# A change to a kernel

A Trainium2 kernel in raw Bass. Each change is traced through the code before it is run; then its result is given, and at the end why.

## The inputs

From the reference program:

~~~python
kernel_name = 'mk_recurrent_d1_jaxref_r8_9f6400'
~~~

The reference program's inputs, by name, type and shape:

~~~text
L0_attn_x: float32 [8, 256, 256]
L0_attn_w_dq: float32 [192, 256]
L0_attn_w_uq: float32 [256, 192]
L0_attn_w_dkv: float32 [64, 256]
L0_attn_w_uk: float32 [256, 64]
L0_attn_w_uv: float32 [256, 64]
L0_attn_w_qr: float32 [1024, 192]
L0_attn_w_kr: float32 [1024, 256]
L0_attn_w_out: float32 [256, 256]
L0_ffn_Wq: float32 [256, 256]
L0_ffn_Wk: float32 [256, 256]
L0_ffn_Wv: float32 [256, 256]
L0_ffn_Wo: float32 [256, 256]
L0_ffn_w_ln1: float32 [256]
L0_ffn_w_ln2: float32 [256]
L0_ffn_Wr: float32 [8, 256]
L0_ffn_Wg: float32 [8, 512, 256]
L0_ffn_Wu: float32 [8, 512, 256]
L0_ffn_Wd: float32 [8, 256, 512]
~~~

## The kernel

This version passes the check below. Parts that the changes do not touch are left out, as marked.

~~~python
from contextlib import ExitStack
import numpy as np
import concourse.bass as bass
from concourse import mybir
F32 = mybir.dt.float32
F32R = mybir.dt.float32r
BF16 = mybir.dt.bfloat16
U32 = mybir.dt.uint32
ALU = mybir.AluOpType
ACT = mybir.ActivationFunctionType
AX = mybir.AxisListType
P = 128
B, S, E = 8, 256, 256
H, D, RD = 16, 16, 64
CQ, CKV = 192, 64
NE, FF = 8, 512
T = B * S
TT = T // P
ET = E // P
HW = RD + D
MROW = HW
G = 4
NG = H // G
PADV = 32
# ... lines 25 to 33 left out
BIG = -1e30
BOUND = 1e30
IT = FF // P
TC = 512
NC = T // TC
WG, WU, WD = 0, ET * FF, 2 * ET * FF
WE = WD + IT * E
def wait(engine, semaphore, value):
    if not isinstance(value, int) or value > 0:
        engine.wait_ge(semaphore, value)
def build(nc, x, w_cols, w_dq, w_uqr, w_dkv, w_ukv, w_out, w_o, w_ln1, w_ln2, w_r, w_experts,
          cosines, sines, ident, mask, mask_t, seen_t, experts_iota, out):
    ctx = ExitStack()
    with ctx:
# ... lines 48 to 51 left out
        xn = sb("xn", [P, TT, E])
        s_dram = nc.dram_tensor("mla_branch", (T, E), F32).ap()
        s_view = s_dram.rearrange("(t p) e -> p t e", p=P)
        idf = sb("idf", [P, P])
        ln2 = sb("ln2", [P, ET])
        wr = sb("wr", [P, ET, NE])
# ... lines 58 to 65 left out
        cos_t = sb("cos_t", [P, ET, HW], F32, early)
        sin_t = sb("sin_t", [P, ET, RD], F32, early)
# ... lines 68 to 80 left out
        v1 = sb("v1", [P, 2, H, PADV], F32, early)
        negm1 = sb("negm1", [P, 2, H], F32, early)
        prep = ExitStack()
        mask_f = sb("mask_f", [P, 2, P], F32, prep)
# ... lines 85 to 92 left out
        seen = sb("seen", [P, 1, P], F32, late)
# ... lines 94 to 99 left out
        v2 = sb("v2", [P, 2, H, PADV], F32, late)
        ex = sb("ex", [P, 2 * G, 3 * P], F32, late)
        ov = sb("ov", [P, NG, S], F32, late)
# ... lines 103 to 106 left out
        negm2 = sb("negm2", [P, 2, H], F32, late)
# ... lines 108 to 118 left out
        lg = sb("lg", [P, TT, NE], F32, moe)
        mx = sb("mx", [P, TT, NE], F32, moe)
        ix = sb("ix", [P, TT, NE], U32, moe)
        ixf = sb("ixf", [P, TT, 2], F32, moe)
        iot = sb("iot", [P, TT, NE], F32, moe)
        gate = sb("gate", [P, 4, TT], F32, moe)
        pick = sb("pick", [P, 2, TT, NE], F32, moe)
        cw = sb("cw", [P, NE, TT], F32, moe)
# ... lines 127 to 130 left out
        xr = sb("xr", [P, TT, E], F32, moe)
        s_tok = sb("s_tok", [P, TT, E], F32, moe)
        gl = sb("gl", [P, 4, E], F32, moe)
# ... lines 134 to 138 left out
        s_k = sem("constants_loaded")
        s_x = [sem("x_first_half_loaded"), sem("x_second_half_loaded")]
# ... lines 141 to 171 left out
        st1 = sem("mla_scores_t")
        ex1 = sem("mla_exp")
        exm1 = sem("mla_exp_masked")
        pv1 = sem("mla_pv")
        ov1 = sem("mla_heads_kept")
# ... lines 177 to 182 left out
        sd = sem("mla_out_kept")
# ... lines 184 to 192 left out
        mx2 = sem("mha_max")
        mtr2 = sem("mha_max_transposed")
        mte2 = sem("mha_max_kept")
        md2 = sem("mha_max_row")
        st2 = sem("mha_scores_t")
        ex2 = sem("mha_exp")
        pv2 = sem("mha_pv")
        ov2 = sem("mha_heads_kept")
# ... lines 201 to 203 left out
        fb2 = sem("mha_heads_back")
        of2 = sem("mha_heads_back_kept")
        o2 = sem("mha_out")
        x2d = sem("ffn_residual")
# ... lines 208 to 232 left out
        yd = sem("y_added")
        iotd = sem("iota_loaded")
        xrd = sem("x_again")
        gld = sem("ffn_silu")
        mud = sem("branches_multiplied")
        fin = sem("result_ready")
        s_out = sem("stored")
        last = B - 1
        N_DIRECT = 2 * ET
        N_COMB = ET * (NG + 1)
        EARLY = TT - 2
        ROUTED = (slice(0, EARLY), slice(EARLY, TT))
        def normalised(t):
            return nc.vector.tensor_scalar(xn[:, t, :], xn[:, t, :], mv[:, t, 0:1], rstd[:, t:t + 1],
                                           ALU.subtract, ALU.mult)
# ... lines 248 to 250 left out
            return w[:, m, KC:VC].rearrange("p (h c) -> p h c", h=H)[:, :, 0:RD]
        block = ctx.enter_context(nc.Block())
        @block.sync
        def _(sp):
            for dst, src in ((w_dq_raw[0:P, 0, :], w_dq[0:P, :]), (w_dq_raw[0:CQ - P, 1, :], w_dq[P:CQ, :]),
# ... lines 256 to 261 stand in the diff
            for dst, src in ((ln2[:, :], w_ln2),
                             (wr[:, :, :], w_r.rearrange("(m p) n -> p m n", p=P)),
                             (wo1[:, :, :], w_out.rearrange("(m p) e -> p m e", p=P)),
                             (wo2[:, :, :], w_o.rearrange("(m p) e -> p m e", p=P))):
                sp.dma_start(dst, src).then_inc(s_c, 16)
            def row1(b):
                sp.wait_ge(mte1, b + 1)
                sp.dma_start(qt[MROW:MROW + 1, :, :], mt[:, :].bitcast(F32)).then_inc(md1, 16)
            def row2(b):
                sp.wait_ge(mte2, b + 1)
                for e in range(2):
                    r = ST * e + MROW2
                    sp.dma_start(qt2[r:r + 1, e:H:2, :].bitcast(F32),
                                 mt[e * H // 2:(e + 1) * H // 2, :].bitcast(F32)).then_inc(md2, 16)
            def store_s(b):
                sp.wait_ge(sd, b + 1)
                sp.dma_start(s_view[:, bass.ds(2 * b, 2), :], s_b[:, :, :]).then_inc(sst, 16)
            with sp.Fori(0, last) as b:
# ... lines 280 to 284 left out
            def load(e, s):
                sp.dma_start(raw[:, s, :], w_experts[e, :, :]).then_inc(rawd[s], 16)
            sp.wait_ge(pv1, NG * B)
            load(0, 0)
            sp.dma_start(iot[:, :, :], experts_iota).then_inc(iotd, 16)
            load(1, 1)
            store_s(last)
            sp.wait_ge(x2d, B)
            sp.wait_ge(sst, 16 * B)
            sp.dma_start(xr[:, :, :], x.rearrange("(t p) e -> p t e", p=P)).then_inc(xrd, 16)
            sp.dma_start(s_tok[:, :, :], s_view).then_inc(xrd, 16)
            with sp.Fori(0, NE // 2 - 1) as i:
                for s in range(2):
                    sp.wait_ge(weld, 2 * i + s + 1)
                    sp.dma_start(raw[:, s, :],
# ... lines 300 to 309 stand in the diff
            nc.gpsimd.memset(tok[:, :, :, RD:P], 0.0)
            nc.gpsimd.memset(v1[:, :, :, :], 0.0)
            nc.gpsimd.memset(v2[:, :, :, :], 0.0)
            nc.gpsimd.memset(ks[:, :, :, :].bitcast(F32), 0.0)
            nc.gpsimd.memset(qs[:, :, :, :].bitcast(F32), 0.0).then_inc(clear, 1)
            pool.wait_ge(clear, 1)
            nc.gpsimd.memset(v1[:, :, :, V1:V1 + 1], 1.0)
            nc.gpsimd.memset(v2[:, :, :, V1:V1 + 1], 1.0)
# ... lines 318 to 324 left out
            def rope_sums(b):
                for n in range(2 * 2 * NG):
                    wait(pool, roped, 16 * b + n + 1)
                    t = tok[:, n % 4, :, 0:RD]
                    nc.gpsimd.tensor_tensor(t, t, swp[:, n % 2, :, :], ALU.add).then_inc(tokd, 1)
            rope_sums(0)
            with pool.Fori(1, B) as b:
                rope_sums(b)
            for k, t in enumerate(ROUTED):
# ... lines 334 to 343 left out
        def _(pe):
# ... lines 345 to 348 left out
            for m in range(ET):
                cols = slice(m * P, (m + 1) * P)
                for c in range(NG + 1):
                    if w >= 8:
                        pe.wait_ge(combl, w - 7)
                    if c < NG:
# ... lines 355 to 362 left out
            def proj(o, c0, n, tt):
                t = slice(tt * P, (tt + 1) * P)
# ... lines 365 to 370 left out
            def max_t(b, negm, mx, mtr):
                wait(pe, mx, 16 * b + H)
                for t in range(2):
                    i = nc.tensor.transpose(ps[2][0:H, t * P:(t + 1) * P], negm[:, t, :], idf[:, :])
                i.then_inc(mtr, 1)
            def project_heads(b, ov_, fa, on_, fb, of_, wo, od):
                def to_tokens():
                    wait(pe, ov_, NG * b + NG)
                    for tt in range(2):
                        for g in range(NG):
                            i = nc.tensor.transpose(ps[6 + tt][:, g * P:(g + 1) * P],
                                                    ov[:, g, tt * P:(tt + 1) * P], idf[:, :])
                    i.then_inc(fa, 1)
                def back():
                    wait(pe, on_, b + 1)
                    for e in range(ET):
                        for tt in range(2):
                            a = otk[:, tt, :, :].rearrange("p h c -> p (h c)")[:, e * P:(e + 1) * P]
                            i = nc.tensor.transpose(ps[6][:, (2 * e + tt) * P:(2 * e + tt + 1) * P], a, idf[:, :])
                    i.then_inc(fb, 1)
                def project():
# ... lines 392 to 397 left out
                return to_tokens, back, project
            def close1(b):
                return project_heads(b, ov1, fa1, on1, fb1, of1, wo1, o1)
            def close2(b):
                return project_heads(b, ov2, fa2, on2, fb2, of2, wo2, o2)
            def transpose_x(b):
                wait(pe, t2e, 8 * b)
                wait(pe, xbd, b + 1)
                for e in range(ET):
                    for tt in range(2):
                        i = nc.tensor.transpose(ps[0][:, (2 * e + tt) * P:(2 * e + tt + 1) * P],
                                                xb[:, tt, e * P:(e + 1) * P], idf[:, :])
                i.then_inc(tr0, 1)
            def stage_p1(b, after):
                wait(pe, v2d, b)
                wait(pe, xtld, b + 1)
                def step_proj(i):
                    tt, c = i // 9, i % 9
                    if i >= 2:
                        j = i - 2
                        if j % 9 == 8:
                            wait(pe, v1d, 2 * b + j // 9 + 1)
                        else:
                            wait(pe, roped, 16 * b + 8 * (j // 9) + j % 9 + 1)
                    if c < 8:
                        c0 = (QC, KC)[c % 2] + (c // 2) * CH
                        proj(ps[i % 2][:, 0:CH], c0, CH, tt).then_inc(p1d, 1)
                    else:
                        proj(ps[i % 2][:, 0:H * D], VC, H * D, tt).then_inc(p1d, 1)
                def step_tr(i, n):
                    wait(pe, tokd, 16 * b + n + 1)
                    if n == 0:
                        wait(pe, mte2, b)
                    if n >= 2:
                        wait(pe, qke, 16 * b + n - 1)
                    for j in range(G):
                        t = nc.tensor.transpose(ps[2 + n % 2][:, j * P:(j + 1) * P], tok[:, n % 4, j, :],
                                                idf[:, :])
                    t.then_inc(tr1, 1)
                order(step_proj, step_tr, after)
# ... lines 438 to 447 left out
            def stage_p2(b, after):
                max_t(b, negm1, mx1, mtr1)
                for u in range(8):
                    if u == 1:
                        wait(pe, mte1, b + 1)
                    if u % 4 == 0:
                        wait(pe, s2d, 4 * b + u // 2 + 2)
                    if u >= 3:
                        wait(pe, t2e, 8 * b + u - 2)
                        if (u - 3) % 2 == 0:
                            wait(pe, t2o, 4 * b + (u - 3) // 2 + 1)
                    a = (qs, ks)[u % 2][:, u // 4, :, :].rearrange("p h c -> p (h c)").bitcast(F32)
                    for j in range(4):
                        p0 = (4 * (u // 2 % 2) + j) * P
                        i = nc.tensor.transpose(bank2(u)[:, j * P:(j + 1) * P], a[:, p0:p0 + P], idf[:, :])
                    i.then_inc(tr2, 1)
                    after.get(u, lambda: None)()
# ... lines 465 to 481 left out
            def max2(b):
                def head(h):
                    if h == 0:
                        wait(pe, t2e, 8 * b + 8)
                        wait(pe, t2o, 4 * b + 4)
                    if h >= 2:
                        wait(pe, mx2, 16 * b + h - 1)
                    raw_scores(ps[2 + h % 2], qt2[:, h, :], kt2[:, h // 2, :]).then_inc(m2d, 1)
                return head
            def heads(b, scores_t, st, ex_, exm, pv, ov_, v, before_h0, before_pv0, max_head, after):
                before_h0()
                def values(g):
                    wait(pe, exm, 16 * b + G * (g + 1))
                    if g == 0:
                        before_pv0()
                    if g >= 2:
                        wait(pe, ov_, NG * b + g - 1)
                    for k, (o0, e0, n) in enumerate(((0, P, S), (P, 0, P))):
                        for j in range(G):
                            h = G * g + j
                            i = mm(ps[6 + g % 2][PADV * j:PADV * (j + 1), o0:o0 + n], v[:, k, h, :],
                                   ex[:, h % (2 * G), e0:e0 + n], k == 0, k == 1, tile_position=(0, PADV * j))
                    i.then_inc(pv, 1)
                for h in range(H):
                    if h >= 2:
                        wait(pe, ex_, 16 * b + h - 1)
                    scores_t(h, ps[4 + h % 2]).then_inc(st, 1)
                    max_head(h)
# ... lines 510 to 516 stand in the diff
            def scores2(h, o):
                mm(o[:, 0:2 * P], kt2[:, h // 2, P:S], qt2[:, h, :], True, False)
                mm(o[:, P:2 * P], idb[:, :], maskb[:, 1, :], False, True)
                mm(o[:, 2 * P:4 * P], kt2[:, h // 2, 0:P], qt2[:, h, :], True, False)
                return mm(o[:, 2 * P:3 * P], idb[:, :], maskb[:, 1, :], False, True)
            def stage_t1(b, after):
                def before_h0():
# ... lines 524 to 536 stand in the diff
            pe.wait_ge(cast, 2)
            pe.wait_ge(combl, N_COMB)
            pe.wait_ge(wdone, ET)
            def next_mha(b):
                return {2: lambda: project_v2(b), 5: lambda: project_qk2(b, 1)}
            def batch(b, first, more):
# ... lines 543 to 560 stand in the diff
                        if h < EARLY:
                            route_transpose(h)
# ... lines 563 to 569 stand in the diff
                wait(pe, xb2d, t + 1)
                if t == 0:
                    wait(pe, mte2, B)
                    wait(pe, t2e, 8 * B)
                    wait(pe, v2d, B)
                if t < EARLY:
                    wait(pe, lgk, t - 3)
                for e in range(ET):
                    i = nc.tensor.transpose(route_bank(t)[:, e * P:(e + 1) * P], xb2[:, t % 2, e * P:(e + 1) * P],
                                            idf[:, :])
                i.then_inc(tr3, 1)
            def route_logits(t):
                wait(pe, ytd, t + 1)
                for e in range(ET):
                    i = mm(route_bank(t)[:, E:E + NE], yt[:, t % 2, e, :], wr[:, e, :], e == 0, e == ET - 1)
                i.then_inc(lgd, 1)
            transpose_x(0)
            stage_p1(0, {17: lambda: project_qk2(0, 0)})
# ... lines 588 to 591 left out
            with pe.Fori(1, last) as b:
                batch(b, False, True)
            batch(last, False, False)
            def gate_up(e, s, c, it):
                n = 16 * e + 4 * c + it
                pe.wait_ge(weld, e + 1)
                for w0, bank, done, free in ((WG, 0, gd, sgd), (WU, 2, ud, hfd)):
                    wait(pe, free, n - 1)
                    k = 0
                    for wt, xt in ((weh, x2h), (wel, x2h), (weh, x2l)):
                        for m in range(ET):
                            a = wt[:, s, w0 + m * FF + it * P:w0 + m * FF + (it + 1) * P]
                            i = mm(ps[bank + it % 2][:, :], a, xt[:, m, bass.ds(c * TC, TC)], k == 0, k == 5)
                            k += 1
                    i.then_inc(done, 1)
            def down(e, s, c, it):
                n = 16 * e + 4 * c + it
                pe.wait_ge(hld, n + 1)
                if it == 0:
                    wait(pe, yd, 4 * e + c)
                for t in range(TC // P):
                    o = ps[4 + t // 2][:, (t % 2) * E:(t % 2 + 1) * E]
                    for k, (a, m) in enumerate(((hh, weh), (hh, wel), (hl, weh))):
                        i = mm(o, a[:, it % 2, t * P:(t + 1) * P], m[:, s, WD + it * E:WD + (it + 1) * E],
                               it == 0 and k == 0 and t % 2 == 0, it == IT - 1 and k == 2)
                i.then_inc(dd, 1)
            def expert(e, s, first, final):
                def chunk(c, nxt, after):
                    for it in range(1, IT):
                        gate_up(e, s, c, it)
                        down(e, s, c, it - 1)
                        after.get(it, lambda: None)()
                    nxt()
                    down(e, s, c, IT - 1)
                if first:
                    def last_transposes():
                        for t in range(EARLY, TT):
                            route_transpose(t)
                    def last_logits():
                        for t in range(EARLY, TT):
                            route_logits(t)
                    chunk(0, lambda: gate_up(e, s, 1, 0), {2: last_transposes, 3: last_logits})
                    pe.wait_ge(x2ld, TT)
                with pe.Fori(1 if first else 0, NC - 1) as c:
                    chunk(c, lambda: gate_up(e, s, c + 1, 0), {})
                chunk(NC - 1, (lambda: None) if final else (lambda: gate_up(e + 1, 1 - s, 0, 0)), {})
            for step in close2(last):
                step()
            pe.wait_ge(x2ld, EARLY)
            pe.wait_ge(lgk, EARLY)
# ... lines 642 to 644 left out
            with pe.Fori(1, NE // 2 - 1) as i:
                for s in range(2):
                    expert(2 * i + s, s, False, False)
            expert(NE - 2, 0, False, False)
            expert(NE - 1, 1, False, True)
        @block.scalar
# ... lines 651 to 663 stand in the diff
                    act.wait_ge(comb, w + 1)
                    o = ps[w % 8]
                    if c < NG:
                        copy(wh[:, m, QC + c * CH:QC + (c + 1) * CH], o[:, 0:CH]).then_inc(combh, 1)
                    else:
                        copy(wh[:, m, KC:VC].rearrange("p (h c) -> p h c", h=H)[:, :, RD:HW],
# ... lines 670 to 679 left out
            act.wait_ge(s_k, 16 * 6)
            copy(idb[:, :], idf[:, :]).then_inc(cast, 1)
            copy(maskb[:, :, :], mask_f[:, :, :]).then_inc(cast, 1)
# ... lines 683 to 686 left out
            def max_t2(b):
                wait(act, mtr2, b + 1)
                wait(act, md1, 16 * b + 16)
                copy(mt[:, :], ps[2][0:H, 0:S]).then_inc(mte2, 1)
            def keep_back(b, fb, of_, od):
                wait(act, fb, b + 1)
                copy(otf[:, :, :].rearrange("p e t -> p (e t)"), ps[6][:, :]).then_inc(of_, 1)
# ... lines 694 to 701 left out
            def stage_p1(b, after):
                if not isinstance(b, int) or b > 0:
                    max_t2(b - 1)
                wait(act, st1, 16 * b)
                wait(act, pv1, NG * b)
                def step_proj(i):
                    if i % 9 == 8:
                        wait(act, p1d, 18 * b + i + 1)
                        copy(v1[:, i // 9, :, 0:D],
                             ps[i % 2][:, 0:H * D].rearrange("p (h c) -> p h c", h=H)).then_inc(v1d, 1)
                def step_tr(i, n):
                    wait(act, tr1, 16 * b + n + 1)
                    g, tt = n % 8 // 2, n // 8
                    copy((qt, kt)[n % 2][:, G * g:G * (g + 1), tt * P:(tt + 1) * P],
                         ps[2 + n % 2][:, :].rearrange("p (h t) -> p h t", h=G)).then_inc(qke, 1)
                order(step_proj, step_tr, after)
            def qk2_high(b, tt):
                wait(act, rbd, b + 1)
                wait(act, p2d, 3 * b + 1 + 2 * tt)
                for a, o in enumerate((qs, ks)):
# ... lines 722 to 724 left out
            def keep_v2(b):
                wait(act, p2d, 3 * b + 2)
                wait(act, pv2, NG * b)
                for tt in range(2):
                    i = nc.scalar.activation(v2[:, tt, :, 0:D],
# ... lines 730 to 732 left out
            def stage_p2(b, after):
                max_t1(b)
                wait(act, st2, 16 * b)
                for u in range(8):
                    wait(act, tr2, 8 * b + u + 1)
                    t = slice(u // 4 * P, (u // 4 + 1) * P)
                    a = bank2(u)[:, :].rearrange("p (h t) -> p h t", h=4)
                    if u % 2 == 0:
                        h0 = 8 * (u // 2 % 2)
                        copy(qt2[0:ST, h0:h0 + 8:2, t], a[0:ST, :, :]).then_inc(t2e, 1)
                    else:
                        copy(kt2[:, 4 * (u // 2 % 2):4 * (u // 2 % 2) + 4, t], a).then_inc(t2e, 1)
                    after.get(u, lambda: None)()
            def exps(b, st, ex_, pv, ov_, pv_before, fa_before, scale, after):
                pv_before()
                def keep(g):
                    if g == 0:
                        fa_before()
                    wait(act, pv, NG * b + g + 1)
                    copy(ov[:, g, :], ps[6 + g % 2][:, 0:S]).then_inc(ov_, 1)
                for h in range(H):
                    g = h // G
                    wait(act, st, 16 * b + h + 1)
                    if h % G == 0 and g >= 2:
                        wait(act, pv, NG * b + g - 1)
                    nc.scalar.activation(ex[:, h % (2 * G), :], ps[4 + h % 2][:, P:4 * P], ACT.Exp,
                                         scale=scale).then_inc(ex_, 1)
                    if h in (9, 13):
                        keep((h - 9) // G)
                    after.get(h, lambda: None)()
                keep(2)
# ... lines 764 to 770 stand in the diff
                exps(b, st1, ex1, pv1, ov1, lambda: wait(act, pv2, NG * b), lambda: wait(act, fa2, b),
                     float(HW) ** -0.5, after)
                if more:
                    stage_p1(b + 1, {4: lambda: keep_back(b, fb1, of1, o1), 14: lambda: rounded(b + 1, 0),
                                     16: lambda: rounded(b + 1, 1)})
                    qk2_high(b + 1, 0)
                    after = {h: lambda h=h: rounded(b + 1, h // 2 + 1) for h in range(2, H - 2, 2)}
# ... lines 778 to 788 stand in the diff
                    keep_back(b, fb2, of2, o2)
            def scaled(t):
                wait(act, tr3, t + 1)
                wait(act, lgd, t - 1)
                wait(act, x2ld, t - 1)
                o = ps[t % 4] if t < EARLY else ps[6 + t % 2]
                for e in range(ET):
                    a = nc.scalar.activation(yt[:, t % 2, e, :], o[:, e * P:(e + 1) * P], ACT.Copy,
                                             scale=ln2[:, e:e + 1])
                a.then_inc(ytd, 1)
            x_high(0)
            act.wait_ge(wdone, N_DIRECT)
            stage_p1(0, {14: lambda: rounded(0, 0), 16: lambda: rounded(0, 1)})
# ... lines 802 to 807 left out
            with act.Fori(1, last) as b:
                batch(b, False, True)
            batch(last, False, False)
            def silu(n, it):
                wait(act, gd, 4 * n + it + 1)
                wait(act, hfd, 4 * n + it - 1)
                nc.scalar.activation(sg[:, it % 2, :], ps[it % 2][:, :], ACT.Silu).then_inc(sgd, 1)
            def silus(n):
                for it in range(IT):
                    silu(n, it)
            for it in range(3):
                silu(0, it)
            for t in range(EARLY, TT):
                scaled(t)
            silu(0, 3)
# ... lines 823 to 834 stand in the diff
                return nc.vector.tensor_copy(o, a)
            def minus(o, a, b):
                return nc.vector.tensor_tensor(o, a, b.bitcast(F32), ALU.subtract)
            for j in range(2):
                dve.wait_ge(s_x[j], 16)
                with dve.Fori(TT // 8 * j, TT // 8 * (j + 1)) as i:
                    for t in range(4):
                        nc.vector.bn_stats(stats[:, bass.ds(4 * i + t, 1), :].rearrange("p o c -> p (o c)"),
                                           xn[:, bass.ds(4 * i + t, 1), :].rearrange("p o e -> p (o e)")
# ... lines 844 to 848 left out
            nc.vector.tensor_scalar(msq[:, :], mv[:, :, 1], EPS, None, ALU.add).then_inc(st_b, 1)
            def products_low(m):
                for c in range(NG + 1):
                    w = (NG + 1) * m + c
                    dve.wait_ge(combh, w + 1)
                    o = ps[w % 8]
                    if c < NG:
                        cs = slice(QC + c * CH, QC + (c + 1) * CH)
                        minus(wl[:, m, cs], o[:, 0:CH], wh[:, m, cs]).then_inc(combl, 1)
                    else:
                        kh, kl = (a[:, m, KC:VC].rearrange("p (h c) -> p h c", h=H)[:, :, RD:HW] for a in (wh, wl))
                        minus(kl, o[:, 0:H * D].rearrange("p (h c) -> p h c", h=H), kh)
                        cs = slice(VC, VC + H * D)
# ... lines 862 to 864 left out
            nc.vector.tensor_tensor(msq[:, :], mv[:, :, 1], rstd[:, :], ALU.mult).then_inc(msd, 1)
            dve.wait_ge(msd, 1)
            nc.vector.tensor_tensor(msq[:, :], msq[:, :], rstd[:, :], ALU.mult).then_inc(msd, 1)
            dve.wait_ge(msd, 2)
            nc.vector.tensor_scalar(msq[:, :], msq[:, :], EPS, None, ALU.add).then_inc(msd, 1)
# ... lines 870 to 876 left out
            def mha_weights_low():
                for m in range(ET):
                    dve.wait_ge(wfh, ET + m + 1)
                    nc.vector.scalar_tensor_tensor(out=wl[:, m, Q2C:WC], in0=w_cols_raw[:, m, H * RD:],
                                                   scalar=ln1[:, m:m + 1], in1=wh[:, m, Q2C:WC].bitcast(F32),
                                                   op0=ALU.mult, op1=ALU.subtract).then_inc(wdone, 1)
            def copy_batch(b):
                wait(dve, tr0, b)
                copy(xb[:, :, :], xn[:, bass.ds(2 * b, 2), :]).then_inc(xbd, 1)
# ... lines 886 to 888 left out
            def close_heads(b, fa, rc, on_, od, keep):
                def normalise():
# ... lines 891 to 896 left out
                    for tt in range(2):
                        a = ps[6 + tt][:, :].rearrange("p (h c) -> p h c", h=H)
                        i = nc.vector.tensor_tensor(otk[:, tt, :, :], a[:, :, 0:D],
                                                    rec[:, tt, :].unsqueeze(2).broadcast_to([P, H, D]), ALU.mult)
                    i.then_inc(on_, 1)
                def kept():
                    wait(dve, od, b + 1)
                    keep(b)
                return normalise, kept
            def keep_s(b):
                wait(dve, sst, 16 * b)
                copy(s_b[:, :, :].rearrange("p t e -> p (t e)"), ps[7][:, :]).then_inc(sd, 1)
            def keep_x2(b):
                a = xn[:, bass.ds(2 * b, 2), :]
                nc.vector.tensor_tensor(a, ps[7][:, :].rearrange("p (t e) -> p t e", t=2), a, ALU.add).then_inc(x2d, 1)
            def close1(b):
                return close_heads(b, fa1, rc1, on1, o1, keep_s)
            def close2(b):
                return close_heads(b, fa2, rc2, on2, o2, keep_x2)
# ... lines 916 to 919 left out
            def stage_p1(b, after):
                for n in range(16):
                    tt = n // 8
                    i = 9 * tt + n % 8
                    wait(dve, p1d, 18 * b + i + 1)
                    wait(dve, tr1, 16 * b + max(n - 3, 0))
                    wait(dve, tokd, 16 * b + max(n - 1, 0))
                    a = ps[i % 2][:, 0:CH].rearrange("p (h c) -> p h c", h=G)
                    nc.vector.tensor_tensor(tok[:, n % 4, :, 0:HW], a,
                                            cos_t[:, tt:tt + 1, :].broadcast_to([P, G, HW]), ALU.mult)
                    sw = a[:, :, 0:RD].rearrange("p h (s d) -> p h s d", s=2)[:, :, ::-1, :]
                    sn = sin_t[:, tt:tt + 1, :].broadcast_to([P, G, RD]).rearrange("p h (s d) -> p h s d", s=2)
                    nc.vector.tensor_tensor(swp[:, n % 2, :, :].rearrange("p h (s d) -> p h s d", s=2), sw, sn,
                                            ALU.mult).then_inc(roped, 1)
                    after.get(n, lambda: None)()
# ... lines 935 to 948 left out
            def causal(b, h):
                wait(dve, ex1, 16 * b + h + 1)
                a = ex[:, h % (2 * G), 0:2 * P].rearrange("p (a q) -> p a q", a=2)
                nc.vector.tensor_tensor(a, a, seen[:, 0:1, :].broadcast_to([P, 2, P]), ALU.min).then_inc(exm1, 1)
            def stage_m2(b, after):
                wait(dve, mtr2, b)
                for h in range(H):
                    maxima(b, h, (h % 2) * (H // 2) + h // 2, negm2, m2d, mx2)
# ... lines 957 to 966 left out
            def split2(b, tt, a):
# ... lines 968 to 971 left out
                nc.vector.scalar_tensor_tensor(
# ... lines 973 to 975 left out
                    op0=ALU.mult, op1=ALU.subtract).then_inc(s2d, 1)
            def odd_heads(b, i):
                wait(dve, tr2, 8 * b + 2 * i + 1)
                t = slice(i // 2 * P, (i // 2 + 1) * P)
# ... lines 980 to 982 left out
            def batch(b, first, more):
                normalise, kept = ((lambda: None),) * 2 if first else close2(b - 1)
                wait(dve, st2, 16 * b)
                odd_heads(b, 0)
                odd_heads(b, 1)
# ... lines 988 to 996 stand in the diff
                    after[7] = lambda: copy_batch(b + 1)
                    after[8] = lambda: copy_rms1(b + 1)
                    after[12] = lambda: x_low(b + 1)
                stage_m2(b, after)
                if more:
                    normalise, kept = close1(b)
                    stage_p1(b + 1, {1: normalise, 7: kept, 12: lambda: rounded(b + 1, 0),
                                     14: lambda: rounded(b + 1, 1)})
                    stage_m1(b + 1, splits(b + 1))
                else:
                    dve.wait_ge(pv1, NG * B)
                    normalise, kept = close1(b)
# ... lines 1009 to 1011 left out
                    for t in range(EARLY):
                        keep_columns(t)
                        keep_logits(t)
                        if t + 2 < EARLY:
                            scale_tokens(t + 2)
                        if t == 4:
                            kept()
            def stats_x2(b):
                dve.wait_ge(x2d, b + 1)
                for t in range(2):
                    nc.vector.bn_stats(stats[:, bass.ds(2 * b + t, 1), :].rearrange("p o c -> p (o c)"),
                                       xn[:, bass.ds(2 * b + t, 1), :].rearrange("p o e -> p (o e)")).then_inc(st_c, 1)
            def mean_squares2(k):
# ... lines 1025 to 1029 left out
                nc.vector.tensor_tensor(msq[:, t], mv[:, t, 0], mv[:, t, 0], ALU.mult).then_inc(ms2, 1)
                dve.wait_ge(ms2, 2 * k + 1)
                nc.vector.scalar_tensor_tensor(out=msq[:, t], in0=msq[:, t], scalar=EPS, in1=mv[:, t, 1],
                                               op0=ALU.add, op1=ALU.add).then_inc(ms2, 1)
            def scale_tokens(t):
                wait(dve, rm2, 1 if t < EARLY else 2)
                wait(dve, tr3, t - 1)
                nc.vector.tensor_scalar(xb2[:, t % 2, :], xn[:, t, :], rstd[:, t:t + 1], None,
                                        ALU.mult).then_inc(xb2d, 1)
            def keep_columns(t):
                wait(dve, ytd, t + 1)
                cs = slice(t * P, (t + 1) * P)
# ... lines 1042 to 1044 left out
            def keep_logits(t):
                wait(dve, lgd, t + 1)
                o = ps[t % 4] if t < EARLY else ps[6 + t % 2]
                copy(lg[:, t, :], o[:, E:E + NE]).then_inc(lgk, 1)
            dve.wait_ge(xnd, 2)
            dve.wait_ge(s_k, 16 * 6)
# ... lines 1051 to 1055 left out
            stage_p1(0, {**later, TT - 2: lambda: rounded(0, 0), TT - 1: lambda: rounded(0, 1)})
# ... lines 1057 to 1061 left out
            with dve.Fori(1, last) as b:
# ... lines 1063 to 1065 left out
            def split_piece(e, s, k):
                cs = slice(k * WE // PIECES, (k + 1) * WE // PIECES)
# ... lines 1068 to 1081 left out
            def gates():
# ... lines 1083 to 1087 left out
                nc.vector.tensor_scalar(gate[:, 0, :], gate[:, 1, :], 1.0, None, ALU.add).then_inc(gch, 1)
# ... lines 1089 to 1091 left out
                nc.vector.tensor_tensor(gate[:, 3, :], gate[:, 1, :], gate[:, 2, :], ALU.mult).then_inc(gch, 1)
                dve.wait_ge(gch, 4)
                dve.wait_ge(iotd, 16)
                for j in range(2):
                    nc.vector.tensor_tensor(pick[:, j, :, :], iot[:, :, :],
                                            ixf[:, :, j:j + 1].broadcast_to([P, TT, NE]), ALU.is_equal).then_inc(gch, 1)
                    dve.wait_ge(gch, 5 + 2 * j)
                    nc.vector.tensor_tensor(pick[:, j, :, :], pick[:, j, :, :],
                                            gate[:, 2 + j, :].unsqueeze(2).broadcast_to([P, TT, NE]),
                                            ALU.mult).then_inc(gch, 1)
                    dve.wait_ge(gch, 6 + 2 * j)
                nc.vector.tensor_tensor(cw[:, :, :].rearrange("p n t -> p t n"), pick[:, 0, :, :], pick[:, 1, :, :],
                                        ALU.add).then_inc(cwd, 1)
                dve.wait_ge(cwd, 1)
            def product(n, it):
                dve.wait_ge(ud, n + 1)
                dve.wait_ge(sgd, n + 1)
                nc.vector.tensor_tensor(hf[:, it % 2, :], ps[2 + it % 2][:, :], sg[:, it % 2, :],
                                        ALU.mult).then_inc(hfd, 1)
                dve.wait_ge(hfd, n + 1)
                copy(hh[:, it % 2, :], hf[:, it % 2, :]).then_inc(hhd, 1)
                dve.wait_ge(hhd, n + 1)
                minus(hl[:, it % 2, :], hf[:, it % 2, :], hh[:, it % 2, :]).then_inc(hld, 1)
            def add_y(e, c):
                dve.wait_ge(dd, 16 * e + 4 * c + 4)
                for t in range(TC // P):
                    a = xn[:, bass.ds(4 * c + t, 1), :].rearrange("p o e -> p (o e)")
                    w_ = cw[:, bass.ds(e, 1), bass.ds(4 * c + t, 1)].rearrange("p a b -> p (a b)")
                    i = nc.vector.scalar_tensor_tensor(out=a, in0=ps[4 + t // 2][:, (t % 2) * E:(t % 2 + 1) * E],
                                                       scalar=w_, in1=a, op0=ALU.mult, op1=ALU.add)
                i.then_inc(yd, 1)
            def expert(e, s, first, final):
                def chunk(c, n, between):
                    for it in range(1, IT):
                        product(n + it, it)
                        between(it - 1)
                    if not (final and isinstance(c, int)):
                        product(n + IT, 0)
                    add_y(e, c)
                    between(IT - 1)
                if not final:
                    c0 = 1 if first else 0
                    chunk(c0, 16 * e + 4 * c0, lambda k: split_piece(e + 1, 1 - s, k))
# ... lines 1135 to 1143 stand in the diff
            for k in range(1, PIECES):
                split_piece(0, 0, k)
            kept()
            stats_x2(last)
            mean_squares2(1)
            product(0, 0)
            for t in range(EARLY, TT):
                scale_tokens(t)
            product(1, 1)
            top_two(range(EARLY))
            product(2, 2)
            for t in range(EARLY, TT):
                keep_columns(t)
            product(3, 3)
            for t in range(EARLY, TT):
                keep_logits(t)
            top_two(range(EARLY, TT))
            gates()
            product(4, 0)
            add_y(0, 0)
            expert(0, 0, True, False)
            expert(1, 1, False, False)
            with dve.Fori(1, NE // 2 - 1) as i:
                for s in range(2):
# ... lines 1168 to 1180 stand in the diff
    def per_head(w, rows):
        return w.reshape(H, rows, w.shape[1])
    w_uqr = np.concatenate([per_head(a["L0_attn_w_qr"], RD), per_head(a["L0_attn_w_uq"], D)], 1).reshape(H * HW, CQ).T
    w_ukv = np.concatenate([a["L0_attn_w_uk"], a["L0_attn_w_uv"]], 0).T
    w_cols = np.concatenate([a["L0_attn_w_kr"], a["L0_ffn_Wq"], a["L0_ffn_Wk"], a["L0_ffn_Wv"]], 0).T
    def lhs(w):
        return w.T.reshape(ET, P, FF).transpose(1, 0, 2).reshape(P, ET * FF)
    experts = np.stack([np.concatenate([
        lhs(a["L0_ffn_Wg"][e]), lhs(a["L0_ffn_Wu"][e]),
        a["L0_ffn_Wd"][e].T.reshape(IT, P, E).transpose(1, 0, 2).reshape(P, IT * E)], 1) for e in range(NE)])
# ... lines 1191 to 1194 left out
    cosines = np.concatenate([c, c, np.ones((S, D), dt)], 1).reshape(2, P, HW).transpose(1, 0, 2)
    sines = np.concatenate([-s, s], 1).reshape(2, P, RD).transpose(1, 0, 2)
    i = np.arange(P)
    mask = np.where(i[None, :] > i[:, None], BIG, 0.0)
    consts = dict(cosines=cosines, sines=sines, ident=np.eye(P), mask=mask, mask_t=mask.T, seen_t=np.where(i[:, None] > i[None, :], 0.0, BOUND),
                  experts_iota=np.broadcast_to(np.arange(NE), (P, TT, NE)))
# ... lines 1201 to 1217 left out
~~~

## The check

Each version is built for the chip and then run in the instruction-level simulator with its race detector on. The run must end, and the outputs must be finite and agree with the reference within bounds. A version can fail by a data race, a semaphore race, a deadlock, NaN or inf, wrong values, a read of memory that it has not written, or a refusal by the build. The simulator fills memory that was never written with NaN and refuses most reads of bytes that still belong to an earlier tile.

## Change 1, to the kernel above

~~~diff
--- before.py
+++ after.py
@@ -256,6 +256,9 @@
                              (w_uqr_raw[0:P, 0, :], w_uqr[0:P, :]), (w_uqr_raw[0:CQ - P, 1, :], w_uqr[P:CQ, :]),
                              (w_dkv_raw[:, :], w_dkv), (w_ukv_raw[:, :], w_ukv)):
                 sp.dma_start(dst, src).then_inc(s_lr, 16)
+            for j in range(2):
+                t = slice(TT // 2 * j, TT // 2 * (j + 1))
+                sp.dma_start(xn[:, t, :], x.rearrange("(t p) e -> p t e", p=P)[:, t, :]).then_inc(s_x[j], 16)
             for dst, src in ((w_cols_raw[:, :, :], w_cols.rearrange("(m p) n -> p m n", p=P)),
                              (ln1[:, :], w_ln1)):
                 sp.dma_start(dst, src).then_inc(s_w, 16)
@@ -300,10 +303,11 @@
                                  w_experts[bass.ds(2 * i + s + 2, 1), :, :].rearrange("o p n -> (o p) n")
                                  ).then_inc(rawd[s], 16)
             o_v = out.rearrange("(t p) e -> p t e", p=P)
-            for j in range(TT // 4):
+            pieces = [slice(4 * j, 4 * j + 4) for j in range(NC - 1)] + [slice(TT - 4, TT - 2), slice(TT - 2, TT)]
+            for j, t in enumerate(pieces):
                 sp.wait_ge(fin, j + 1)
-                sp.dma_start(o_v[:, 4 * j:4 * j + 4, :], xr[:, 4 * j:4 * j + 4, :]).then_inc(s_out, 16)
-            sp.wait_ge(s_out, 16 * (TT // 4))
+                sp.dma_start(o_v[:, t, :], xr[:, t, :]).then_inc(s_out, 16)
+            sp.wait_ge(s_out, 16 * len(pieces))
         @block.gpsimd
         def _(pool):
             nc.gpsimd.memset(mhalf[:, :], -0.5)
@@ -510,7 +514,7 @@
                     if h >= G and h % G == G - 1:
                         values(h // G - 1)
                     after.get(h, lambda: None)()
-                values(NG - 1)
+                return lambda: values(NG - 1)
             def scores1(h, o):
                 mm(o[:, P:2 * P], kt[:, h, P:S], qt[:, h, P:S], True, True)
                 return mm(o[:, 2 * P:4 * P], kt[:, h, 0:P], qt[:, h, :], True, True)
@@ -524,13 +528,14 @@
                     wait(pe, ex2, 16 * b)
                     wait(pe, md1, 16 * b + 16)
                     wait(pe, v1d, 2 * b + 2)
-                heads(b, scores1, st1, ex1, exm1, pv1, ov1, v1, before_h0, lambda: wait(pe, x2d, b), max2(b), after)
+                return heads(b, scores1, st1, ex1, exm1, pv1, ov1, v1, before_h0, lambda: wait(pe, x2d, b), max2(b), after)
             def stage_t2(b, max_head, after):
                 def before_h0():
                     wait(pe, ex1, 16 * b + 16)
                     wait(pe, md2, 32 * b + 32)
                     wait(pe, v2d, b + 1)
-                heads(b, scores2, st2, ex2, ex2, pv2, ov2, v2, before_h0, lambda: wait(pe, sd, b + 1), max_head, after)
+                heads(b, scores2, st2, ex2, ex2, pv2, ov2, v2, before_h0, lambda: wait(pe, sd, b + 1), max_head,
+                      after)()
             pe.wait_ge(s_c, 16 * 4)
             pe.wait_ge(s_k, 16 * 6)
             pe.wait_ge(clear, 2)
@@ -543,18 +548,22 @@
                 after2, after1 = {}, {}
                 if not first:
                     to_tokens, back, project = close2(b - 1)
-                    after2 = {0: to_tokens, 5: back}
-                    after1 = {1: project}
+                    after2 = {0: to_tokens, 7: back}
+                    after1 = {2: project}
                 stage_p2(b, after2)
                 if more:
                     after1[10] = lambda: transpose_x(b + 1)
-                stage_t1(b, after1)
+                last_values = stage_t1(b, after1)
                 if more:
                     to_tokens, back, project = close1(b)
-                    stage_p1(b + 1, {0: lambda: max_t(b, negm2, mx2, mtr2), 1: to_tokens, 4: back, 7: project,
+                    def after_first():
+                        last_values()
+                        max_t(b, negm2, mx2, mtr2)
+                    stage_p1(b + 1, {0: after_first, 1: to_tokens, 4: back, 7: project,
                                      17: lambda: project_qk2(b + 1, 0)})
                     stage_t2(b, max1(b + 1), next_mha(b + 1))
                 else:
+                    last_values()
                     max_t(b, negm2, mx2, mtr2)
                     closing = dict(zip((0, 3, 5), close1(b)))
                     def between(h):
@@ -563,7 +572,8 @@
                         if 1 <= h <= EARLY:
                             route_logits(h - 1)
                         closing.get(h, lambda: None)()
-                    stage_t2(b, lambda h: None, {h: lambda h=h: between(h) for h in range(H)})
+                    between(0)
+                    stage_t2(b, lambda h: None, {h: lambda h=h: between(h + 1) for h in range(H - 1)})
             def route_bank(t):
                 return ps[t % 4] if t < EARLY else ps[6 + t % 2]
             def route_transpose(t):
@@ -651,13 +661,9 @@
         def _(act):
             def copy(o, a):
                 return nc.scalar.activation(o, a, ACT.Copy)
-            for j in range(2):
-                t = slice(TT // 2 * j, TT // 2 * (j + 1))
-                act.dma_start(xn[:, t, :], x.rearrange("(t p) e -> p t e", p=P)[:, t, :]).then_inc(s_x[j], 16)
-                if j == 0:
-                    for dst, src in ((idf[:, :], ident), (mask_f[:, 0, :], mask), (mask_f[:, 1, :], mask_t), (seen[:, 0, :], seen_t),
-                                     (cos_t[:, :, :], cosines), (sin_t[:, :, :], sines)):
-                        act.dma_start(dst, src).then_inc(s_k, 16)
+            for dst, src in ((idf[:, :], ident), (mask_f[:, 0, :], mask), (mask_f[:, 1, :], mask_t),
+                             (seen[:, 0, :], seen_t), (cos_t[:, :, :], cosines), (sin_t[:, :, :], sines)):
+                act.dma_start(dst, src).then_inc(s_k, 16)
             def products_high(m):
                 for c in range(NG + 1):
                     w = (NG + 1) * m + c
@@ -764,7 +770,7 @@
                 keep(3)
             act.wait_ge(clear, 2)
             def batch(b, first, more):
-                stage_p2(b, {} if first else {6: lambda: keep_back(b - 1, fb2, of2, o2)})
+                stage_p2(b, {} if first else {7: lambda: keep_back(b - 1, fb2, of2, o2)})
                 after = {1: lambda: keep_v2(b)}
                 if more:
                     after[11] = lambda: x_high(b + 1)
@@ -778,11 +784,12 @@
                     after[7] = lambda: qk2_high(b + 1, 1)
                 else:
                     max_t2(b)
-                    after = {h: lambda h=h: scaled(h) for h in range(EARLY)}
+                    after = {h: lambda h=h: scaled(h + 1) for h in range(EARLY - 1)}
                     def scaled3():
                         scaled(3)
                         keep_back(b, fb1, of1, o1)
-                    after[3] = scaled3
+                    after[2] = scaled3
+                    scaled(0)
                 exps(b, st2, ex2, pv2, ov2, lambda: wait(act, pv1, NG * b + NG), lambda: wait(act, fa1, b + 1),
                      float(D) ** -0.5, after)
                 if not more:
@@ -823,12 +830,23 @@
             act.wait_ge(gch, 1)
             nc.scalar.activation(gate[:, 1, :], gate[:, 0, :], ACT.Exp).then_inc(gex, 1)
             silus(1)
-            with act.Fori(2, NE * NC) as n:
+            with act.Fori(2, NE * NC - NC + 1) as n:
                 silus(n)
-            for j in range(TT // 4):
-                act.wait_ge(yd, NE * NC - (TT // 4) + j + 1)
-                act.wait_ge(mud, j)
-                nc.scalar.activation(gl[:, :, :], xn[:, 4 * j:4 * j + 4, :], ACT.Silu).then_inc(gld, 1)
+            def ffn_silu(j):
+                act.wait_ge(yd, NE * NC - NC + j + 1)
+                wait(act, mud, j)
+                if j < NC - 1:
+                    nc.scalar.activation(gl[:, :, :], xn[:, 4 * j:4 * j + 4, :], ACT.Silu).then_inc(gld, 1)
+                else:
+                    for k in range(2):
+                        nc.scalar.activation(gl[:, 2 * k:2 * k + 2, :], xn[:, 4 * j + 2 * k:4 * j + 2 * k + 2, :],
+                                             ACT.Silu).then_inc(gld, 1)
+            for c in range(1, NC):
+                for it in range(IT):
+                    silu(NE * NC - NC + c, it)
+                    if it == 2:
+                        ffn_silu(c - 1)
+            ffn_silu(NC - 1)
         @block.vector
         def _(dve):
             def copy(o, a):
@@ -988,9 +1006,9 @@
                 normalise()
                 odd_heads(b, 2)
                 odd_heads(b, 3)
-                after = {2: kept}
+                after = {3: kept}
                 if not first:
-                    after[4] = lambda: stats_x2(b - 1)
+                    after[5] = lambda: stats_x2(b - 1)
                 if not more:
                     after[8] = lambda: mean_squares2(0)
                 if more:
@@ -1135,9 +1153,16 @@
                     with dve.Fori(c0 + 1, NC) as c:
                         chunk(c, 16 * e + 4 * c, lambda k: None)
                 else:
-                    with dve.Fori(0, NC - 1) as c:
-                        chunk(c, 16 * e + 4 * c, lambda k: None)
-                    chunk(NC - 1, 16 * e + 4 * (NC - 1), lambda k: None)
+                    for c in range(NC):
+                        chunk(c, 16 * e + 4 * c, lambda k: (c > 0 and k == 2) and result(c - 1, 4 * c - 4, 4 * c))
+            def result(n, t0, t1):
+                t = slice(t0, t1)
+                wait(dve, xrd, 32)
+                wait(dve, gld, n + 1)
+                nc.vector.tensor_tensor(s_tok[:, t, :], s_tok[:, t, :], gl[:, t0 % 4:t0 % 4 + t1 - t0, :],
+                                        ALU.mult).then_inc(mud, 1)
+                wait(dve, mud, n + 1)
+                nc.vector.tensor_tensor(xr[:, t, :], xr[:, t, :], s_tok[:, t, :], ALU.add).then_inc(fin, 1)
             normalise, kept = close2(last)
             split_piece(0, 0, 0)
             normalise()
@@ -1168,13 +1193,8 @@
                     expert(2 * i + s, s, False, False)
             expert(NE - 2, 0, False, False)
             expert(NE - 1, 1, False, True)
-            dve.wait_ge(xrd, 32)
-            for j in range(TT // 4):
-                t = slice(4 * j, 4 * j + 4)
-                dve.wait_ge(gld, j + 1)
-                nc.vector.tensor_tensor(s_tok[:, t, :], s_tok[:, t, :], gl[:, :, :], ALU.mult).then_inc(mud, 1)
-                dve.wait_ge(mud, j + 1)
-                nc.vector.tensor_tensor(xr[:, t, :], xr[:, t, :], s_tok[:, t, :], ALU.add).then_inc(fin, 1)
+            result(NC - 1, TT - 4, TT - 2)
+            result(NC, TT - 2, TT)
 def laid_out(f):
     a = {k: np.asarray(v) for k, v in f.items()}
     dt = np.float32
~~~

### Trace

**Step 1. The hunks.**
1. SP now issues the two `xn` loads (`s_x[j]`) after the `s_lr` loads.
2. Stores become five pieces (4, 4, 4, 2, 2 tiles) behind `fin >= j+1`; the final wait is `s_out >= 80`.
3. PE `heads` returns `values(3)` as a lambda; `stage_t1` passes it up, `stage_t2` calls it at once.
4. PE `batch`: `back` moves to u=7 and `project` to h=2. `last_values` runs inside `stage_p1(b+1)` at key 0, before `max_t`. Banks 6, 7; `pv1`, `ex`, `v1`.
5. PE last batch: `between(0)` precedes `stage_t2`, and `between(h+1)` follows head h.
6. ACT keeps only the six `s_k` loads.
7. ACT `keep_back(b-1)` moves to u=7. `scaled(0)` precedes `exps`, and `scaled(h+1)` follows exp h.
8. ACT tail: `Fori(2, 29)`, then `ffn_silu` interleaved; `gl`, `gld`, `mud`, `yd`.
9. DVE `kept` moves to 3 and `stats_x2` to 5.
10. DVE `result` runs inside the final expert and twice after it; `s_tok`, `xr`, `fin`.

**Step 2. Loads.** Each half of `xn` keeps its own semaphore, and DVE still has `dve.wait_ge(s_x[j], 16)`. `s_k` still gets 6×16 = 96, matching `16 * 6`. A plain fp32 copy is legal on SP. No waits were removed with the ACT block.

**Step 3. Moved `back`, `keep_back`, `project`.**
- PE u=7: transposes, `tr2 = 8b+8`, then `back` waits `on2 >= b`. DVE gives that in `normalise`, after `odd_heads(b,1)`, which needs only `tr2 >= 8b+3`.
- ACT u=7: copy, `t2e = 8b+8`, then `keep_back` waits `fb2 >= b`. PE's `back` has no wait on ACT's u=7, so no cycle forms.
- Does `values(0)` (ps[6], at h=7) overwrite the bank that `keep_back` reads? It waits `x2d >= b`, given by `keep_x2` after `o2`. `project` consumes the `otf` that `keep_back` wrote (its lines are left out). Also `exm1` follows ACT exps, which come after `keep_back` on ACT.
- `bank2(u)` and `order` are left out.

**Step 4. DVE `kept` at 3.** It waits `o2 >= b`, from PE `project` after h=2. PE h=2 needs `ex1 >= 16b+1` and `mx2 >= 16b+1`, both given before DVE reaches h=3. PE h=4 needs `mx2 >= 16b+3` (DVE h=2), so it is not held. `stats_x2(b-1)` still waits `x2d >= b` itself.

**Step 5. Deferred `values(3)`.** It waits `exm1 >= 16b+16` and `ov1 >= 4b+2`, writes ps[7], and reads `v1[:, k, 12..15]` and `ex` slots 4..7.
- Ahead of it, PE runs the first `step_proj` steps: waits `v2d >= b+1` (ACT `keep_v2`, h=1) and `xtld >= b+2` (DVE `x_low`, h=12). If `step_tr(0)` also precedes key 0, it waits `tokd >= 16(b+1)+1` and `mte2 >= b+1`.
- Is `mte2 >= b+1` a cycle? It comes from ACT `max_t2(b)`, which needs `mtr2 >= b+1` from the `max_t` placed at key 0. The passing version has `max_t` at key 0, so key 0 fires before `step_tr(0)`. Otherwise the passing version would wait on itself.
- Steps with i ≥ 2 wait `roped`, from DVE `stage_p1(b+1)`, whose n=0 needs `p1d`, `tr1 >= 16(b+1)` and `tokd`, all independent of `pv1`.
- ACT `keep(3)` waits `pv1 >= 4b+4`, now given after `proj(0)`, which needs nothing later on ACT.
- Overwrite of `v1`? ACT `stage_p1(b+1)` has `wait(act, pv1, NG * b)` with b+1, which is 4b+4.
- Overwrite of `ex`? The next `exps` starts with `wait(act, pv1, NG * b + NG)`.
- `to_tokens` at key 1 waits `ov1 >= 4b+4` before writing ps[6], ps[7]. `proj` uses ps[0], ps[1] only.

**Step 6. Last batch, PE `between(0)` early.** `route_transpose(0)` waits `xb2d >= 1`, `mte2 >= 8`, `t2e >= 64`, `v2d >= 8`. ACT `max_t2(7)` needs `mtr2 >= 8`, given by `max_t` just before. `to_tokens` waits `ov1 >= 32`, which `keep(3)` gives ahead of `max_t2`. DVE's first `scale_tokens` calls (lines left out) follow `pv1 >= 32` and `rm2`, neither depending on `stage_t2`. ACT `scaled(0)` waits `tr3 >= 1`, given before `to_tokens`.

Trips:
- PE h=0: `scores2`, then `between(1)`: transpose 1 (`xb2d >= 2`) and logits 0 (`ytd >= 1`, from `scaled(0)`).
- PE h=2: `ex2 >= 113`, then `between(3)`: transpose 3 (`xb2d >= 4`), logits 2 (`ytd >= 3`, from `scaled(2)` after exp 1), `back` (`on1 >= 8`). ACT after exp 2 runs `scaled(3)` (`tr3 >= 4`, `lgd >= 2`, `x2ld >= 2`), then `keep_back` (`fb1 >= 8`).
- PE h=4: `between(5)`: transpose 5 needs `xb2d >= 6`, from DVE loop t=3. `project` gives `o1`, and DVE `kept` at t=4 gives `sd`, which `values(0)` at h=7 waits for.
- Last: `scaled(13)` after exp 12, `between(13)` at h=12, `between(14)` (logits 13) at h=13. `between(15)` at h=14 does nothing. All 14 tiles are covered.

Bank reuse: transpose t is guarded by `lgk >= t-3`. ps[2] is guarded by `mte2`, and ps[3] by `t2e` and earlier waits. `tr3` counts still rise in t order.

**Step 7. Tail counts.** ACT `silus` covers n=0, 1, `Fori` 2..28, then 29..31: 32 chunks. `ffn_silu(0)` follows `silu(29,2)` and waits `yd >= 29`, the `add_y` of chunk 28.
- DVE chunk c=0 (base 112) runs products 113, 114, 115. `isinstance(c, int)` is now true for c=0, 1, 2, because the final expert loops with `for c in range(NC)`. So `if not (final and isinstance(c, int)): product(n + IT, 0)` is skipped on every chunk. Before the change, only `chunk(NC - 1, ...)` had an int c, while the `Fori` variable let 116, 120 and 124 run.
- Product 112 comes from expert 6's last chunk. After product 115, `hfd = hld = 116`.

**Step 8. Following the skip.**
- `add_y(7,0)` waits `dd >= 116`. PE runs `nxt()` = `gate_up(7,1,1,0)` (n=116, waits `sgd`, `hfd >= 115`: met), then `down` n=115 (`hld >= 116`: met). So `yd = 29`.
- PE `gate_up` n=117 (`hfd >= 116`) runs. `down(7,1,1,0)` with n=116 waits `pe.wait_ge(hld, 117)`.
- DVE c=1: `product(117, 1)` waits `ud >= 118` (given by `gate_up` 117) and `sgd >= 118`. ACT `silu(29,1)` waits `gd >= 118` and `hfd >= 116`: met. The multiply writes `hf[:,1]` and raises `hfd` to 117.
- Next is `dve.wait_ge(hfd, n + 1)` = 118. Only DVE's own later products increment `hfd`, so the count stays at 117 for ever.
- Races on the way? The `hf[:,1]` write follows product 115's `minus` read on DVE with no semaphore wait of its own on `hld`. It is ordered all the same: `ud >= 118` comes from `gate_up` 117, issued after `down` 115's `hld >= 116` wait. ps[3] was freed at `hfd >= 116`. PE cannot overwrite unread ps[2], since `gate_up` 118 sits behind `down` 116, which is stuck at `hld >= 117`. ACT stops at `silu(29,2)` on `gd >= 119`.

**Step 9. Remaining places.** `result` is defined before `expert` is called. The `gl` slices are 0:4, then 0:2 (t0=12) and 2:4 (t0=14). `gld`, `mud` and `fin` would each reach 5, matching five pieces. `ffn_silu(j)` waits `mud >= j` before rewriting `gl`. None of this is reached.

**Step 10. Weighing.** Steps 2 to 6 close on printed waits; the left-out `order` and `bank2` leave a small doubt over an earlier fault. The skipped `product(116, 0)` is certain on every schedule. DVE should stall at `hfd >= 118`, PE at `hld >= 117`, and SP at `fin >= 1`. The forecast is a deadlock in the final expert's second chunk.

Verdict before the run: it deadlocks (chance of passing: 3 in 100).

### Result

The version deadlocked.

~~~text
DeadlockException: Deadlock detected!
simulate(): machine quiescent with 7 timeline(s) still parked — deadlock:
  Core 0: DVE waits for an instruction of its own.
  The program has branches, so an instruction said to be still to come may never run.
  Core 0: DVE is stuck at I-7881 (TensorCopy, kernel.py:853): h_done (Sem195) is 117 and must be >= 118. DVE I-7886 (TensorTensor, kernel.py:1127) would add 1, but comes 3 instructions after this wait, on the same engine; 7 more instructions would add to it.
  Core 0: PE is stuck at I-4374 (RegisterAlu, just before kernel.py:350): h_low (Sem197) is 116 and must be >= 117. DVE I-7883 (TensorTensor, kernel.py:855) would add 1, but comes 1 instruction after I-7881, where DVE is stuck; 8 more instructions would add to it.
  Core 0: SP is stuck at I-131 (DMACopy, kernel.py:309): result_ready (Sem204) is 0 and must be >= 1. DVE I-7902 (TensorTensor, kernel.py:1165) would add 1, but comes 12 instructions after I-7881, where DVE is stuck; 4 more instructions would add to it.
  Core 0: PL is stuck at I-7994 (EventSemaphore, just after kernel.py:339): barrier_Pool_Activation_PE_DVE_SP_gather (Sem96) is 0 and must be >= 4. SP I-7991 (Drain, just after kernel.py:309) would add 1, but comes 6 instructions after I-131, where SP is stuck; 3 more instructions would add to it.
  Core 0: ACT is stuck at I-5471 (EventSemaphore, just before kernel.py:821): hg_done (Sem192) is 118 and must be >= 119. PE I-4362 (Matmult, kernel.py:350) adds 1 on each pass of its loop, and PE is stuck in that loop at I-4374; 6 more instructions would add to it.
~~~

## Trying a fix

Steps 7 and 8 found this fault: `h_done` (`hfd`) at 117 against 118 on DVE, `h_low` (`hld`) at 116 against 117 on PE. The repair must restore `product(n + IT, 0)` for chunks 0 to 2 and skip it only at `c == NC - 1`.

~~~diff
--- before.py
+++ after.py
@@ -1144,5 +1144,5 @@
                         product(n + it, it)
                         between(it - 1)
-                    if not (final and isinstance(c, int)):
+                    if not (final and c == NC - 1):
                         product(n + IT, 0)
                     add_y(e, c)
~~~

Products 116, 120 and 124 return, so `hfd` and `hld` again count every product to 128. For the other experts `final` is false, so no loop register is compared. The risk is the tail that never ran: `result(c - 1)` waits `gld >= c`, which `ffn_silu(c - 1)` gives after `yd >= 28 + c`, already raised by the preceding `add_y`. `gl` is guarded by `mud`, and `gld`, `mud` and `fin` reach 5. Passing is likely; the left-out `order` leaves little doubt. Chance of passing: 92 in 100.

The patched version passed the check.

The run confirms that the one-line patch ends the deadlock and that the interleaved tail finishes with correct values in the simulator; the patched version was not run on a chip. It cures the fault, adds no wait and keeps every part of the change. The moved loads and the deferred `values(3)` were not tested alone. No other printed place needs the same repair.

## Why change 1 failed

The rule comes from the code: each wait value `n + 1` assumes that every earlier product has incremented once, so only product 128, for which PE issues no `gate_up`, may be skipped. Before the change, the `dve.Fori` variable was no int, which kept the test true for chunks 0 to 2. A chip would hang too (not run); the Trainium skill, "Debugging Trainium Hangs", lists unsatisfiable semaphore waits as a cause.

The trace in hindsight. Step 7 decided it and step 8 carried it to the counts, which match the message; step 10 named the wait of SP. One statement of step 5 is too wide: not every step with i ≥ 2 waits `roped`, since at i = 10 the test `j % 9 == 8` makes `step_proj` wait `v1d`, which ScalarE gives only after its wait on `pv1`. This did not affect the forecast. Steps 3, 5 and 6 rested partly on left-out lines (`order`, `bank2`, `project`, the first `scale_tokens` calls), and step 5 inferred where key 0 fires from the passing version. The failing run reached the final expert, and the patched version passes, so those doubts are settled for the simulator, as are the counts of step 9.

To carry over. When a `Fori` loop is replaced by a Python `range`, find every `isinstance(..., int)` test on the loop variable in its body and in the functions it calls, since each can now take the other branch. Then recount the increments of each semaphore against the wait values for the trips that changed branch.
